# A change to a kernel

A Trainium2 kernel in Tile. Each change is traced through the code before it is run; then its result is given, and at the end why.

## The inputs

From the reference program:

~~~python
kernel_name = 'mk_sandwich_d2_jaxref_r8_d8c273'
~~~

The reference program's inputs, by name, type and shape:

~~~text
L0_attn_x: float32 [4, 1024, 128]
L0_attn_time_decay: float32 [128]
L0_attn_time_first: float32 [128]
L0_attn_time_shift: float32 [1, 1, 128]
L0_attn_Wk: float32 [128, 128]
L0_attn_Wv: float32 [128, 128]
L0_attn_Wr: float32 [128, 128]
L0_attn_Wck: float32 [512, 128]
L0_attn_Wcv: float32 [128, 512]
L0_attn_Wcr: float32 [128, 128]
L0_attn_ln1_w: float32 [128]
L0_attn_ln1_b: float32 [128]
L0_attn_ln2_w: float32 [128]
L0_attn_ln2_b: float32 [128]
L0_ffn_w_gate: float32 [16, 128]
L0_ffn_w1_e: float32 [16, 64, 128]
L0_ffn_w3_e: float32 [16, 64, 128]
L0_ffn_w2_e: float32 [16, 128, 64]
L0_ffn_w1_s: float32 [128, 128]
L0_ffn_w3_s: float32 [128, 128]
L0_ffn_w2_s: float32 [128, 128]
L1_attn_Wq: float32 [128, 128]
L1_attn_Wk: float32 [128, 128]
L1_attn_Wv: float32 [128, 128]
L1_attn_Wbeta: float32 [128, 32]
L1_attn_bbeta: float32 [32]
L1_attn_Wo: float32 [128, 128]
L1_attn_bo: float32 [128]
L1_attn_ln_gamma: float32 [128]
L1_attn_ln_beta: float32 [128]
L1_ffn_attn_norm_w: float32 [128]
L1_ffn_ffn_norm_w: float32 [128]
L1_ffn_wq: float32 [128, 128]
L1_ffn_wk: float32 [32, 128]
L1_ffn_wv: float32 [32, 128]
L1_ffn_wo: float32 [128, 128]
L1_ffn_gate_w: float32 [8, 128]
L1_ffn_expert_w: float32 [8, 128, 128]
~~~

## The kernel

This version passes the check below. Parts that the changes do not touch are left out, as marked.

~~~python
from collections import deque
from contextlib import ExitStack
import numpy as np
import concourse.bass as bass
import concourse.tile as tile
from concourse import mybir
from concourse.masks import make_causal_mask, make_identity
from concourse._compat import with_exitstack
FP = mybir.dt.float32
BF = mybir.dt.bfloat16
AF = mybir.ActivationFunctionType
ALU = mybir.AluOpType
AX = mybir.AxisListType
PSUM = bass.MemoryType.PSUM
P = 128
NB = 4
T = 1024
CH = 512
NH = T // CH
NBLK = T // P
# ... lines 21 to 25 left out
VI = {n: i for i, n in enumerate(VECS)}
def r3(ap, a):
    return ap.rearrange("p (a b) -> p a b", a=a)
@with_exitstack
def sandwich(ctx: ExitStack, tc: tile.TileContext, x, vecs, cmats, rope, wa, wb, wc, wd, out):
# ... lines 31 to 39 stand in the diff
    center, mean, selden = (cm[:, i * P : (i + 1) * P] for i in range(3))
    into = r3(cm[:, 3 * P :], 2)
# ... lines 42 to 46 left out
    xT = [const.tile([P, T], FP, name=f"xT{b}") for b in range(NB)]
    means = const.tile([P, NB, NBLK], FP, name="means")
# ... lines 49 to 57 left out
    wbt = pb.tile([P, 3 * 1024 + 3 * 128 + 16], FP, name="wbt")
# ... lines 59 to 68 left out
    eps5 = filled(1e-5, "eps5")
# ... lines 70 to 72 left out
    class Room:
        def __init__(self, pool, stage, bufs, sbuf=None, own=""):
            self.pool, self.stage, self.bufs, self.sbuf, self.own = pool, stage, bufs, sbuf, own
        def __call__(self, shape, name, dt=FP):
            return self.pool.tile(shape, dt, tag="mm" + self.stage, name=name, bufs=self.bufs)
        def scratch(self, tag, shape=(P, CH), bufs=2):
            return self.sbuf.tile(list(shape), FP, tag=tag + self.own, name=tag, bufs=bufs)
    def chunk(h):
        return slice(h * CH, (h + 1) * CH)
    def rstd(var, eps, scale=1.0, to=None):
        r = var if to is None else to
        nc.scalar.activation(r, var, AF.Ln, bias=eps, scale=scale)
        nc.scalar.activation(r, r, AF.Exp, scale=-0.5)
        return r
    def mean_square(pp, src, bias=0.0):
# ... lines 88 to 93 stand in the diff
        nc.scalar.activation(dst, dst, AF.Ln, bias=one)
        nc.scalar.activation(dst, dst, AF.Exp, scale=-1.0)
    def project(pp, lhsT, rhs, name):
        ps = pp([P, CH], name)
        nc.tensor.matmul(ps, lhsT=lhsT, rhs=rhs, start=True, stop=True)
        return ps
    def topk(vals, nb, n_e, k, restart, pool):
# ... lines 101 to 106 stand in the diff
        nc.vector.tensor_tensor(sel, vals, thr, op=ALU.is_gt)
# ... lines 108 to 113 stand in the diff
        flat = "p n e -> p (n e)"
        nc.vector.tensor_tensor_scan(
# ... lines 116 to 121 stand in the diff
        return sel
    def restarts(nb, n_e, pool, name):
# ... lines 124 to 127 left out
    def normalized(w, nb, n_e, plus, pool):
        s = pool.tile([P, nb, 1], FP, name="wsum")
        nc.vector.tensor_reduce(s, w, AX.X, ALU.add)
# ... lines 131 to 133 left out
        nc.vector.tensor_mul(w, w, s.to_broadcast([P, nb, n_e]))
    nfirst = const.tile([P, 1], FP, name="nfirst")
    nc.gpsimd.tensor_scalar_mul(nfirst, vec("time_first"), -1.0)
    def stage_a(b, pp):
# ... lines 138 to 141 left out
        x1 = buf("x1", (P, T))
        h2 = buf("h2", (P, T + 1))
# ... lines 144 to 152 left out
        def keep(t, which, h):
            if h + 1 < NH:
                nc.gpsimd.tensor_copy(carry[:, which : which + 1], t[:, CH : CH + 1])
        def sigmoid_steps(dst, src, plus=0.0):
            nc.vector.tensor_scalar(dst, src, plus, -41.0, ALU.add, ALU.max)
# ... lines 158 to 162 left out
        for h in range(NH):
# ... lines 164 to 172 left out
            pt = pp([P, CH], "x_t")
# ... lines 174 to 177 left out
            var = mean_square(pp, xT[b][:, c])
            yield
            rs = rstd(var, eps5, to=pp.scratch("rs"))
# ... lines 181 to 241 left out
            var = mean_square(pp, pc_)
            yield
            rs = rstd(var, eps5, to=pp.scratch("rs"))
# ... lines 245 to 250 left out
        for h in range(NH):
# ... lines 252 to 261 left out
            for j in range(4):
                kc = pa.tile([P, CH], FP, tag="kc", name="kc", bufs=4)
                nc.scalar.activation(kc, project(pp, wat[:, 3 + j, :], xx2, "kc_ps"), AF.Relu)
                nc.scalar.activation(kc, kc, AF.Square)
                kcs.append(kc)
# ... lines 267 to 270 left out
            yield from later_r
# ... lines 272 to 274 left out
            pc_ = project(pp, center, rc, "ln_c")
            var = mean_square(pp, pc_)
            yield
            rs = rstd(var, eps5, to=pp.scratch("rs"))
            yield
            nc.vector.tensor_mul(rc, pc_, rs)
            nc.gpsimd.tensor_add(xT[b][:, c], xT[b][:, c], rc)
            yield
    tri = pb.tile([P, 4, 4], FP, name="tri")
# ... lines 284 to 286 left out
    restart16 = restarts(NBLK, 16, pb, "restart16")
    w1 = r3(wbt[:, 0:1024], 8)
    w3 = r3(wbt[:, 1024:2048], 8)
    w2 = r3(wbt[:, 2048:3072], 8)
    w1s, w3s, w2s = (wbt[:, 3072 + i * P : 3072 + (i + 1) * P] for i in range(3))
    wgate = wbt[:, 3456:3472]
    def centered(w3d, n, pool, name):
        m = pool.tile([P, n, 1], FP, name=name, bufs=1)
        nc.vector.tensor_reduce(m, w3d, AX.X, ALU.add)
        nc.vector.tensor_scalar_mul(m, m, 1.0 / P)
        nc.gpsimd.tensor_sub(w3d, w3d, m.to_broadcast([P, n, P]))
    centered(w2, 8, pb, "w2mean")
    centered(w2s.unsqueeze(1), 1, pb, "w2smean")
    ready_b = {}
    def gates_b(b, pp):
# ... lines 302 to 311 stand in the diff
        for n in range(NBLK):
# ... lines 313 to 330 stand in the diff
        nc.vector.tensor_tensor(second, hi[:, :, 0], hi[:, :, 1], op=ALU.min)
        other = pb.tile([P, NBLK * 4], FP, name="other")
# ... lines 333 to 338 stand in the diff
        gt = pb.tile(shape, FP, name="gt")
        nc.vector.tensor_tensor(gt, theirs, mine, op=ALU.is_gt)
        ge = pb.tile(shape, FP, name="ge")
# ... lines 342 to 347 stand in the diff
        masked = pb.tile([P, NBLK, 16], FP, name="masked")
# ... lines 349 to 355 stand in the diff
        for h in range(NH):
# ... lines 357 to 404 stand in the diff
    wrot = const.tile([P, 2, P], FP, name="wrot", bufs=1)
    for i in range(2):
        src = wqk[i].rearrange("p (h a d) -> p h a d", a=2, d=4)
        dst = wrot[:, i, :].rearrange("p (h a d) -> p h a d", a=2, d=4)
        nc.gpsimd.tensor_copy(dst[:, :, 0, :], src[:, :, 1, :])
        nc.gpsimd.tensor_copy(dst[:, :, 1, :], src[:, :, 0, :])
    wbrep = const.tile([P, 2, P], FP, name="wbrep", bufs=1)
    for c in range(2):
        nc.gpsimd.tensor_copy(
            wbrep[:, c, :].rearrange("p (h d) -> p h d", d=8),
            wbeta[:, :, c : c + 1].to_broadcast([P, 16, 8]),
        )
    centered(wo_c.unsqueeze(1), 1, const, "womean")
# ... lines 418 to 420 left out
    with tc.tile_pool(name="pp0", bufs=1, space=PSUM) as pp0:
        for i, name in enumerate(("bo", "ln_beta")):
            ps = pp0.tile([P, 1], FP, name="less_ps", bufs=1)
            nc.tensor.matmul(ps, lhsT=center, rhs=vec(name), start=True, stop=True)
            nc.vector.tensor_copy(less[:, i : i + 1], ps)
    bo_c, beta_c = less[:, 0:1], less[:, 1:2]
    rope3 = rope.rearrange("p (a t) -> p a t", a=2)
    LAG = 8
# ... lines 429 to 442 stand in the diff
                return pc.tile([P, CH], FP, tag=f"st{i}", name=f"st{i}")
            tags = ["qs", "st0", "qs", "st1", "qs", "beta0", "qs", "st0", "qs", "st1", "beta1", "phi0"]
            tag = tags[own["n"] % len(tags)]
            own["n"] += 1
            return pc.tile([P, CH], FP, tag=tag, name=f"st{i}", bufs={"qs": 5, "st0": 2, "st1": 2}.get(tag, 1))
        behind_c = pc.tile([P, 2, 9], FP, tag="behind_c", name="behind_c")
        for h in range(NH):
            c = chunk(h)
            n2 = pc.tile([P, CH], FP, tag="n2", name="n2", bufs=1)
            if banks is None:
                phi = [pc.tile([P, CH], FP, tag=f"phi{i}", name=f"phi{i}", bufs=1) for i in range(2)]
                beta = [pc.tile([P, CH], FP, tag=f"beta{i}", name=f"beta{i}", bufs=1) for i in range(2)]
            else:
                phi = [
                    banks.tile([P, CH], FP, tag="q", name="q_phi"),
# ... lines 458 to 465 stand in the diff
            nc.vector.tensor_mul(n2, xT[b][:, c], rs)
            yield
            pv = project(pp, wv_c, n2, "v_ps")
            yield
            v = pc.tile([P, CH], FP, tag="o", name="v")
            nc.scalar.copy(v, pv)
            yield
            rows = dram.tile([P, CH], FP, tag="v", name="v_rows")
            nc.sync.dma_start(out=rows, in_=v)
            by_e = rows.rearrange("(h e) t -> e h t", e=8)
# ... lines 476 to 487 stand in the diff
                    pbt = beta[i]
                    nc.tensor.matmul(pbt, lhsT=wbrep[:, i, :], rhs=n2, start=True, stop=True)
                yield
                nc.gpsimd.tensor_add(u, u, w)
                nc.vector.tensor_scalar(beta[i], pbt, vec(f"bbeta{i}"), -41.0, ALU.add, ALU.max)
                yield
                nc.vector.tensor_scalar_min(w, u, 0.0)
                nc.scalar.activation(beta[i], beta[i], AF.Exp, scale=-1.0)
                nc.scalar.activation(beta[i], beta[i], AF.Ln, bias=one)
                yield
                nc.scalar.activation(w, w, AF.Exp)
                nc.scalar.activation(beta[i], beta[i], AF.Exp, scale=-1.0)
                yield
                nc.vector.scalar_tensor_tensor(phi[i], u, 0.0, w, op0=ALU.max, op1=ALU.add)
# ... lines 502 to 504 left out
            order = [8, 0, 1, 2, 3, 4, 5, 6, 7]
            values, kvs, sts, sums_e = {}, {8: k}, {}, {}
            def fetch(e):
                values[e] = pc.tile([P, CH], FP, tag="vrep", name="vrep", bufs=3)
                nc.sync.dma_start(out=values[e], in_=by_e[e].unsqueeze(1).to_broadcast([16, 8, CH]))
            def keyed(e):
                kvs[e] = pc.tile([P, CH], FP, tag="kv", name="kv")
                nc.gpsimd.tensor_mul(kvs[e], values.pop(e), k)
            def scan(e, i):
# ... lines 514 to 516 left out
                nc.vector.tensor_tensor_scan(
                    sts[e][i], beta[i], kvs[e], before if h else 0.0, op0=ALU.mult, op1=ALU.add,
                )
            def add(e):
                s0, s1 = sts.pop(e)
                if h + 1 < NH:
                    for i, st in enumerate((s0, s1)):
                        nc.scalar.copy(behind_c[:, i, e : e + 1], st[:, CH - 1 : CH])
                if banks is None:
                    sums_e[e] = [pc.tile([P, CH], FP, tag="qs", name="qs", bufs=5)]
                    nc.gpsimd.tensor_add(sums_e[e][0], s0, s1)
                else:
                    sums_e[e] = [s0, s1]
# ... lines 530 to 535 left out
            for n, e in enumerate(order + [None, None, None]):
# ... lines 537 to 545 left out
                if 1 <= n <= len(order):
                    add(order[n - 1])
                yield
                if 2 <= n <= len(order) + 1:
                    times_q(order[n - 2])
                yield
                if n == 3:
                    den = pp([P, CH], "den_ps")
                    parts = sums_e.pop(8)
                    for m, s_ in enumerate(parts):
                        nc.tensor.matmul(den, lhsT=selden, rhs=s_, start=(m == 0), stop=(m == len(parts) - 1))
                    yield
                    qz = pc.tile([P, CH], FP, tag="qz", name="qz", bufs=1)
                    nc.scalar.activation(qz, den, AF.Ln, bias=eps6)
                    nc.scalar.activation(qz, qz, AF.Exp, scale=-1.0)
                if n in ((7, 11) if banks is None else (6, 10)):
                    part = n // 8
                    pn = pp([P, CH], "num_ps")
                    four = [sums_e.pop(4 * part + e4) for e4 in range(4)]
                    for m in range(len(four[0])):
                        for e4 in range(4):
                            nc.tensor.matmul(
                                pn[32 * e4 : 32 * e4 + 32, :], lhsT=into[:, part, :], rhs=four[e4][m],
# ... lines 569 to 571 left out
                    o = pc.tile([P, CH], FP, tag="o", name="o")
                    nc.vector.tensor_mul(o, pn, qz)
                    os.append(o)
            yield
            po = pp([P, CH], "o_ps")
# ... lines 577 to 583 stand in the diff
            rs = rstd(var, eps5)
            yield
            nc.vector.tensor_mul(hh, hh, rs)
# ... lines 587 to 593 stand in the diff
            rs = rstd(var, eps5)
            yield
            nc.vector.tensor_mul(ho, ho, rs)
            yield
# ... lines 598 to 603 stand in the diff
    pp_c = ctx.enter_context(tc.tile_pool(name="pp1c", bufs=1, space=PSUM))
    banks_b, banks_a, banks_q = ExitStack(), ExitStack(), ExitStack()
    pp_b = banks_b.enter_context(tc.tile_pool(name="pp1b", bufs=1, space=PSUM))
    pp_a = banks_a.enter_context(tc.tile_pool(name="pp1a", bufs=1, space=PSUM))
    SIDE, BEHIND = 3, 12
    rooms_a = [Room(pp_a, "a", 3, pa, f"_{i}") for i in range(SIDE)]
    room_b = Room(pp_b, "b", 3, pb)
    running, waiting = [], list(range(NB))
    count = 0
    while running or waiting:
        if waiting and (len(running) == 0 or (len(running) < SIDE and count >= BEHIND)):
            b = waiting.pop(0)
            running.append(stage_a(b, rooms_a[b % SIDE]))
            count = 0
        running = [g for g in running if not next(g, True)]
        count += 1
    banks_a.close()
# ... lines 621 to 639 stand in the diff
    nc.gpsimd.tensor_copy(identb, ident)
    later = pk.tile([P, 4, P], BF, name="later")
# ... lines 642 to 644 left out
        nc.gpsimd.tensor_copy(later[:, k, :], m)
    wv_d, wo_d, wgate_d = wdt[:, 160:192], wdt[:, 192:320], wdt[:, 320:328]
# ... lines 647 to 659 stand in the diff
    moving = deque()
    now, due = [0], []
    def later_on(ticks, fn):
        due.append((now[0] + ticks, fn))
    def heads(b, h):
        c = chunk(h)
        if h == 0:
            vas[b] = pe.tile([P, NBLK, 4, 32], FP, tag="va", name="va")
# ... lines 668 to 674 stand in the diff
        n3 = n3s[b, h] = pe.tile([P, CH], FP, tag="n3", name="n3", bufs=4)
        a = pe.tile([P, CH], FP, tag="a", name="a", bufs=1)
        var = yield from mean_square_steps(room_f, xT[b][:, c])
        rs = rstd(var, eps5, to=room_f.scratch("rs"))
        both = rstd(var, eps11, scale=1.0 + 1e-6)
        yield
        nc.gpsimd.tensor_mul(n3, xT[b][:, c], rs)
# ... lines 682 to 701 stand in the diff
            nc.tensor.matmul(pv[:, j, :], lhsT=a[:, j * P : (j + 1) * P], rhs=wv_d, start=True, stop=True)
        yield
# ... lines 704 to 728 stand in the diff
        ms = pe.tile([P, 2, 16], FP, tag="ms", name="ms", bufs=3)
        def late(h0):
            sc = to_max([P, CH], "sm")
            view = r3(sc[:, : in_bank * n_s], in_bank)
# ... lines 733 to 739 stand in the diff
                view[:, :, n_s - P :], lhsT=identb, rhs=later[:, :in_bank, :], start=False, stop=True,
                skip_group_check=True,
            )
# ... lines 743 to 749 stand in the diff
            left = pe.tile([P, 16], FP, tag="ml", name="ml", bufs=3)
            top = ms[:, 0]
            if half:
# ... lines 753 to 757 left out
            def turned():
                pm = to_max([48, P], "m_ps", BF)
                nc.tensor.transpose(pm, mp.rearrange("p i h -> p (i h)"), identb)
                def kept():
                    mt = pe.tile([48, P], BF, tag="mt", name="mt", bufs=3)
                    nc.vector.tensor_copy(mt, pm)
                    def placed():
                        for k in range(3):
                            nc.sync.dma_start(
                                out=qr[KROWS + k : KROWS + k + 1, :, tb], in_=mt[16 * k : 16 * k + 16, :]
                            )
                    later_on(3, placed)
                later_on(1, kept)
            later_on(5, turned)
        units = [lambda h0=h0: late(h0) for h0 in range(0, 16, in_bank)]
        if half:
# ... lines 774 to 781 stand in the diff
                if (j, g) == (0, 0):
                    pavs[b, i] = pp([P, CH], "av")
                nc.tensor.matmul(
                    pavs[b, i][32 * g : 32 * g + 32, :], lhsT=va[:, j, g, :], rhs=pr, start=(j == 0), stop=(j == i),
                )
            if j == i:
                later_on(1, finish)
# ... lines 789 to 798 stand in the diff
                nc.gpsimd.affine_select(
                    out=every, in_=every, compare_op=ALU.is_ge, fill=0.0, base=0,
# ... lines 801 to 825 stand in the diff
        yield from wait_for_it()
        nc.scalar.activation(den, den, AF.Ln)
        nc.scalar.activation(den, den, AF.Exp, scale=-1.0)
        yield
        yield
        nc.gpsimd.tensor_mul(num, num, den)
# ... lines 832 to 838 stand in the diff
    def experts(b, h):
        yield from wait_for_it()
        yield from project_out(b, h)
# ... lines 842 to 860 stand in the diff
        yield
        nc.scalar.activation(lg, lg, AF.Exp)
        yield
        yield
        nc.vector.tensor_mul(sel, sel, lg)
        normalized(sel, 4, 8, 0.0, pd)
# ... lines 867 to 877 stand in the diff
        row = dram.tile([8, CH], FP, tag="row", name="row")
        nc.sync.dma_start(out=row, in_=comb)
# ... lines 880 to 912 stand in the diff
        yield
# ... lines 914 to 924 stand in the diff
        nc.sync.dma_start(
            out=out[b, h * CH : (h + 1) * CH, :].rearrange("(n p) c -> p n c", p=P), in_=last,
# ... lines 927 to 929 left out
    blocks = [(b, i) for b in range(NB) for i in range(NBLK)]
    def units_of(n):
        first = weighted(*blocks[n])
# ... lines 933 to 941 stand in the diff
            yield u
            while done < len(second) and (done + 1) * len(first) <= (k + 1) * len(second):
                yield second[done]
# ... lines 945 to 957 stand in the diff
    def advance():
        if next(coming, True):
            owed[0] = -1.0e9
    def tick():
        now[0] += 1
        while due and min(due, key=lambda d: d[0])[0] <= now[0]:
# ... lines 964 to 966 left out
        if moving and next(moving[0], True):
            moving.popleft()
        owed[0] += PER_TICK
        if owed[0] >= 1.0:
            owed[0] -= 1.0
            advance()
        owed[1] = min(owed[1] + PER_TICK_BEHIND, 1.0)
        if behind_it and owed[1] >= 1.0:
            owed[1] -= 1.0
            if next(behind_it[0], True):
# ... lines 977 to 1011 stand in the diff
        while held:
            held[0][0]()
            tick()
        while due or behind_it:
            tick()
def _constants():
# ... lines 1018 to 1026 left out
    freq = np.arange(T, dtype=np.float32)[:, None] * inv.astype(np.float32)[None, :]
    cos, sin = np.cos(freq).T, np.sin(freq).T
    rope = np.zeros((P, 2, T), np.float32)
# ... lines 1030 to 1033 left out
def _arrays(i):
# ... lines 1035 to 1045 left out
    def rows(w):
        return w.reshape(-1, P, w.shape[1]).transpose(1, 0, 2).reshape(P, -1)
    wa = [a[L0 + "Wk"].T, a[L0 + "Wv"].T, a[L0 + "Wr"].T, a[L0 + "Wck"].T, rows(a[L0 + "Wcv"].T), a[L0 + "Wcr"].T]
# ... lines 1049 to 1065 left out
def kernel(**inputs):
# ... lines 1067 to 1070 left out
    for name, a in _arrays(inputs).items():
        a = np.ascontiguousarray(a)
        arrays[f"in_{name}_dram"] = a
        args.append(nc.dram_tensor(f"in_{name}_dram", a.shape, mybir.dt.from_np(a.dtype), kind="ExternalInput").ap())
# ... lines 1075 to 1079 left out
~~~

## The check

Each version is built for the chip and then run in the instruction-level simulator with its race detector on. The run must end, and the outputs must be finite and agree with the reference within bounds. A version can fail by a data race, a semaphore race, a deadlock, NaN or inf, wrong values, a read of memory that it has not written, or a refusal by the build. The simulator fills memory that was never written with NaN and refuses most reads of bytes that still belong to an earlier tile. Tile gives a tile its slot at its first write; tiles of one tag take their slots in the order in which the code first writes them, while other ready work may be reordered; a deadlock over slots is found when the kernel is built.

## Change 1, to the kernel above

~~~diff
--- before.py
+++ after.py
@@ -31,9 +31,9 @@
     nc = tc.nc
     const = ctx.enter_context(tc.tile_pool(name="const", bufs=1))
     dram = ctx.enter_context(tc.tile_pool(name="dram", bufs=2, space=bass.MemoryType.DRAM))
-    for_a, for_b = ExitStack(), ExitStack()
+    for_a = ExitStack()
     pa = for_a.enter_context(tc.tile_pool(name="pa", bufs=1, side="left"))
-    pb = for_b.enter_context(tc.tile_pool(name="pb", bufs=1, side="right"))
+    pb = ctx.enter_context(tc.tile_pool(name="pb", bufs=1, side="right"))
     nc.scalar.preload_act_table_set("natural_log_exp_and_others")
     cm = const.tile([P, 3 * P + 64], FP, name="cm")
     nc.sync.dma_start(out=cm, in_=cmats)
@@ -88,6 +88,13 @@
         sq = pp.scratch("rs")
         nc.scalar.activation(sq, src, AF.Square, bias=bias)
         return project(pp, mean, sq, "ln_v")
+    def mean_square_steps(pp, src):
+        sq = pp.scratch("rs")
+        nc.scalar.activation(sq, src, AF.Square)
+        yield
+        ps = project(pp, mean, sq, "ln_v")
+        yield
+        return ps
     def sigmoid(dst, src, plus=0.0):
         nc.vector.tensor_scalar(dst, src, plus, -41.0, ALU.add, ALU.max)
         nc.scalar.activation(dst, dst, AF.Exp, scale=-1.0)
@@ -101,6 +108,7 @@
         v8 = pool.tile([P, nb, 8], FP, name="v8")
         for n in range(nb):
             nc.vector.max(out=v8[:, n, :], in_=vals[:, n, :])
+        yield
         shape = [P, nb, n_e]
         thr = v8[:, :, k - 1 : k].to_broadcast(shape)
         sel = pool.tile(shape, FP, name="sel")
@@ -108,6 +116,7 @@
         eq = pool.tile(shape, FP, name="eq")
         nc.vector.tensor_tensor(eq, vals, thr, op=ALU.is_equal)
         left = pool.tile([P, nb, 1], FP, name="left")
+        yield
         nc.vector.tensor_reduce(left, sel, AX.X, ALU.add)
         nc.vector.tensor_scalar(left, left, -1.0, float(k), ALU.mult, ALU.add)
         nth = pool.tile(shape, FP, name="nth")
@@ -116,6 +125,7 @@
             nth.rearrange(flat), restart.rearrange(flat), eq.rearrange(flat), 0.0,
             op0=ALU.mult, op1=ALU.add,
         )
+        yield
         nc.vector.tensor_tensor(nth, nth, left.to_broadcast(shape), op=ALU.is_le)
         nc.vector.tensor_mul(eq, eq, nth)
         nc.vector.tensor_add(sel, sel, eq)
@@ -302,10 +312,10 @@
         n1 = []
         ready_b[b] = n1, dram.tile([16, 8, T], FP, tag="rows", name="rows")
         for h in range(NH):
-            var = mean_square(pp, xT[b][:, chunk(h)])
-            yield
+            var = yield from mean_square_steps(pp, xT[b][:, chunk(h)])
             rs = rstd(var, eps5)
-            n1.append(pb.tile([P, CH], FP, tag="n1", name="n1", bufs=3))
+            yield
+            n1.append(pb.tile([P, CH], FP, tag="n1", name="n1", bufs=2))
             nc.vector.tensor_mul(n1[h], xT[b][:, chunk(h)], rs)
             yield
         pg = pp([P, NBLK, 16], "gate_ps")
@@ -313,18 +323,23 @@
             nc.tensor.matmul(
                 pg[:, n, :], lhsT=n1[n // 4][:, n % 4 * P : (n % 4 + 1) * P], rhs=wgate, start=True, stop=True
             )
-        yield
+            if n % 4 == 3:
+                yield
         s = pb.tile([P, NBLK, 16], FP, name="s")
         nc.vector.tensor_scalar_max(s, pg, -87.0)
+        yield
         nc.scalar.activation(s, s, AF.Exp, scale=-1.0)
+        yield
         nc.vector.tensor_scalar_add(s, s, 1.0)
         nc.vector.reciprocal(s, s)
+        yield
         pairs = s.rearrange("p n (a b) -> p (n a) b", b=2)
         hi = pb.tile([P, NBLK * 4, 2], FP, name="hi")
         lo = pb.tile([P, NBLK * 4, 2], FP, name="lo")
         flat = "p a b -> p (a b)"
         nc.vector.tensor_max(hi.rearrange(flat), pairs[:, :, 0], pairs[:, :, 1])
         nc.vector.tensor_tensor(lo.rearrange(flat), pairs[:, :, 0], pairs[:, :, 1], op=ALU.min)
+        yield
         best = pb.tile([P, NBLK * 4], FP, name="best")
         nc.vector.tensor_max(best, hi[:, :, 0], hi[:, :, 1])
         second = pb.tile([P, NBLK * 4], FP, name="second")
@@ -333,6 +348,7 @@
         nc.vector.tensor_max(other, lo[:, :, 0], lo[:, :, 1])
         nc.vector.tensor_max(second, second, other)
         nc.vector.tensor_add(best, best, second)
+        yield
         shape = [P, NBLK, 4, 4]
         mine = r3(best, NBLK).unsqueeze(3).to_broadcast(shape)
         theirs = r3(best, NBLK).unsqueeze(2).to_broadcast(shape)
@@ -342,6 +358,7 @@
         nc.vector.tensor_tensor(ge, theirs, mine, op=ALU.is_equal)
         nc.vector.tensor_mul(ge, ge, tri.unsqueeze(1).to_broadcast(shape))
         nc.vector.tensor_add(gt, gt, ge)
+        yield
         allowed = pb.tile([P, NBLK, 4], FP, name="allowed")
         nc.vector.tensor_reduce(allowed, gt, AX.X, ALU.add)
         nc.vector.tensor_single_scalar(allowed, allowed, 2.0, op=ALU.is_lt)
@@ -349,7 +366,8 @@
         m4 = masked.rearrange("p n (g e) -> p n g e", g=4)
         a4 = allowed.unsqueeze(3).to_broadcast(shape)
         nc.vector.tensor_mul(m4, s.rearrange("p n (g e) -> p n g e", g=4), a4)
-        sel = topk(masked, NBLK, 16, 4, restart16, pb)
+        sel = yield from topk(masked, NBLK, 16, 4, restart16, pb)
+        yield
         nc.vector.tensor_mul(sel, sel, s)
         normalized(sel, NBLK, 16, 1e-6, pb)
         yield
@@ -357,48 +375,60 @@
             pt = pp([16, CH], "comb_ps")
             for j in range(4):
                 nc.tensor.transpose(pt[:, j * P : (j + 1) * P], sel[:, h * 4 + j, :], ident)
-            comb = pb.tile([16, CH], FP, tag="comb", name="comb")
+            yield
+            comb = pb.tile([16, CH], FP, tag="gate", name="comb", bufs=3)
             nc.scalar.copy(comb, pt)
+            yield
             nc.sync.dma_start(
                 out=ready_b[b][1][:, :, chunk(h)], in_=comb.unsqueeze(1).to_broadcast([16, 8, CH])
             )
             yield
-    def stage_b(b, pp):
-        n1, rows = ready_b.pop(b)
-        pairs_of = rows.rearrange("(c e) k t -> c (e k) t", e=2)
-        for h in range(NH):
-            c = chunk(h)
-            py = pp([P, CH], "y_ps")
-            hid = []
-            def add_up(last):
-                w, a = hid.pop(0)
-                nc.tensor.matmul(py, lhsT=w, rhs=a, start=(w is w2s), stop=last)
-            for j in [8, 0, 1, 2, 3, 4, 5, 6, 7]:
-                shared = j == 8
-                pgate = project(pp, w1s if shared else w1[:, j, :], n1[h], "g_ps")
-                pup = project(pp, w3s if shared else w3[:, j, :], n1[h], "u_ps")
-                a = pb.tile([P, CH], FP, tag="hid", name="hid", bufs=4)
-                nc.vector.tensor_scalar_max(a, pgate, -41.0)
-                g = pb.tile([P, CH], FP, tag="g", name="g", bufs=2)
-                nc.scalar.activation(g, a, AF.Exp, scale=-1.0)
+    def gate_of(b, h, j):
+        gate = pb.tile([P, CH], FP, tag="gate", name="gate", bufs=3)
+        rows = ready_b[b][1].rearrange("(c e) k t -> c (e k) t", e=2)
+        nc.sync.dma_start(out=gate, in_=rows[j][:, chunk(h)].unsqueeze(1).to_broadcast([16, 8, CH]))
+        return gate
+    def stage_b(b, h, pp, bank_y):
+        n1, c = ready_b[b][0][h], chunk(h)
+        order = [8, 0, 1, 2, 3, 4, 5, 6, 7]
+        py = bank_y([P, CH], "y")
+        pgs, pups, acts, sigs = {}, {}, {}, {}
+        gates = {j: gate_of(b, h, j) for j in range(3)}
+        for n in range(len(order) + 3):
+            if n < len(order):
+                j = order[n]
+                pgs[n] = project(pp, w1s if j == 8 else w1[:, j, :], n1, "g_ps")
+            if n - 1 in acts:
+                g = sigs[n - 1] = pb.tile([P, CH], FP, tag="g", name="g", bufs=2)
+                nc.scalar.activation(g, acts[n - 1], AF.Exp, scale=-1.0)
                 nc.scalar.activation(g, g, AF.Ln, bias=one)
                 nc.scalar.activation(g, g, AF.Exp, scale=-1.0)
-                nc.vector.tensor_mul(a, pup, a)
-                if not shared:
-                    gate = pb.tile([P, CH], FP, tag="gate", name="gate", bufs=3)
-                    nc.sync.dma_start(out=gate, in_=pairs_of[j][:, c].unsqueeze(1).to_broadcast([16, 8, CH]))
-                    nc.gpsimd.tensor_mul(a, a, gate)
-                nc.vector.tensor_mul(a, a, g)
-                hid.append((w2s if shared else w2[:, j, :], a))
-                if len(hid) > 2:
-                    add_up(False)
-                yield
-            add_up(False)
-            add_up(True)
-            rs = rstd(mean_square(pp, py), eps5, to=pp.scratch("rs"))
-            nc.vector.tensor_mul(rs, py, rs)
-            nc.gpsimd.tensor_add(xT[b][:, c], xT[b][:, c], rs)
-            yield
+                nc.vector.tensor_mul(acts[n - 1], pups.pop(n - 1), acts[n - 1])
+            if n - 2 in sigs:
+                nc.vector.tensor_mul(acts[n - 2], acts[n - 2], sigs.pop(n - 2))
+            yield
+            if n < len(order):
+                acts[n] = pb.tile([P, CH], FP, tag="hid", name="hid", bufs=4)
+                nc.vector.tensor_scalar_max(acts[n], pgs.pop(n), -41.0)
+                pups[n] = project(pp, w3s if j == 8 else w3[:, j, :], n1, "u_ps")
+            if n >= 2 and n - 1 < len(order):
+                nc.gpsimd.tensor_mul(acts[n - 1], acts[n - 1], gates.pop(order[n - 1]))
+                if order[n - 1] + 3 < 8:
+                    gates[order[n - 1] + 3] = gate_of(b, h, order[n - 1] + 3)
+            if n >= 3:
+                j_ = order[n - 3]
+                nc.tensor.matmul(
+                    py, lhsT=w2s if j_ == 8 else w2[:, j_, :], rhs=acts.pop(n - 3),
+                    start=(n == 3), stop=(n - 3 == len(order) - 1),
+                )
+            yield
+        var = yield from mean_square_steps(pp, py)
+        rs = rstd(var, eps5, to=pp.scratch("rs"))
+        yield
+        nc.vector.tensor_mul(rs, py, rs)
+        yield
+        nc.gpsimd.tensor_add(xT[b][:, c], xT[b][:, c], rs)
+        yield
     wqk = [wct[:, i * P : (i + 1) * P] for i in range(2)]
     wv_c, wo_c = wct[:, 2 * P : 3 * P], wct[:, 3 * P : 4 * P]
     wbeta = wct[:, 4 * P :].rearrange("p (h c) -> p h c", c=2)
@@ -429,14 +459,7 @@
     def wait_for_it():
         for _ in range(LAG):
             yield
-    def mean_square_steps(pp, src):
-        sq = pp.scratch("rs")
-        nc.scalar.activation(sq, src, AF.Square)
-        yield
-        ps = project(pp, mean, sq, "ln_v")
-        yield
-        return ps
-    def stage_c(b, pp, banks=None):
+    def stage_c(b, pp, banks=None, then=None):
         own = {"n": 0}
         def state(i):
             if banks is None:
@@ -458,8 +481,9 @@
                     pc.tile([P, CH], FP, tag="phi1", name="phi1", bufs=1),
                 ]
                 beta = [banks.tile([P, CH], FP, tag=f"beta{i}", name=f"beta{i}_ps") for i in range(2)]
-            turn = pc.tile([P, 2, CH], FP, tag="turn", name="turn", bufs=1)
-            nc.sync.dma_start(out=turn, in_=rope3[:, :, c])
+            turn = [pc.tile([P, CH], FP, tag="vrep", name=f"turn{i}", bufs=3) for i in range(2)]
+            for i in range(2):
+                nc.sync.dma_start(out=turn[i], in_=rope3[:, i, c])
             var = yield from mean_square_steps(pp, xT[b][:, c])
             rs = rstd(var, eps5)
             yield
@@ -476,12 +500,12 @@
             for i in range(2):
                 straight = project(pp, wqk[i], n2, "qk_ps")
                 yield
-                u = pc.tile([P, CH], FP, tag="u", name="u", bufs=1)
-                w = pc.tile([P, CH], FP, tag="w", name="w", bufs=1)
-                nc.vector.tensor_mul(u, straight, turn[:, 0, :])
+                u = pc.tile([P, CH], FP, tag="kv", name="u")
+                w = pc.tile([P, CH], FP, tag="kv", name="w")
+                nc.vector.tensor_mul(u, straight, turn[0])
                 turned = project(pp, wrot[:, i, :], n2, "rot_ps")
                 yield
-                nc.vector.tensor_mul(w, turned, turn[:, 1, :])
+                nc.vector.tensor_mul(w, turned, turn[1])
                 if banks is None:
                     pbt = project(pp, wbrep[:, i, :], n2, "beta_ps")
                 else:
@@ -577,7 +601,7 @@
             for i in range(2):
                 nc.tensor.matmul(po, lhsT=wo_c, rhs=os[i], start=(i == 0), stop=(i == 1))
             yield
-            hh = pc.tile([P, CH], FP, tag="u", name="hh", bufs=1)
+            hh = pc.tile([P, CH], FP, tag="kv", name="hh")
             nc.vector.scalar_tensor_tensor(hh, po, bo_c, n2, op0=ALU.add, op1=ALU.add)
             yield
             var = yield from mean_square_steps(pp, hh)
@@ -587,7 +611,7 @@
             yield
             pg = project(pp, gcenter, hh, "g_ps")
             yield
-            ho = pc.tile([P, CH], FP, tag="w", name="ho", bufs=1)
+            ho = pc.tile([P, CH], FP, tag="kv", name="ho")
             nc.scalar.activation(ho, pg, AF.Identity, bias=beta_c)
             yield
             var = yield from mean_square_steps(pp, ho)
@@ -598,6 +622,8 @@
             yield
             nc.gpsimd.tensor_add(xT[b][:, c], xT[b][:, c], ho)
             yield
+            if then is not None:
+                yield from then(b, h)
     def whole(steps):
         for _ in steps:
             pass
@@ -621,19 +647,14 @@
     for_a.close()
     pc = ctx.enter_context(tc.tile_pool(name="pc", bufs=2, side="left", reuse_waits="tile"))
     room_c = Room(pp_c, "c", 2, pc)
-    def experts_b(b):
-        ahead = gates_b(b + 1, room_b) if b + 1 < NB else iter(())
-        for n, _ in enumerate(stage_b(b, room_b)):
-            if n in (3, 5) or 10 < n < 18:
-                next(ahead, None)
-        whole(ahead)
     pp_q = banks_q.enter_context(tc.tile_pool(name="pp1q", bufs=1, space=PSUM, reuse_waits="tile"))
     whole(gates_b(0, room_b))
-    experts_b(0)
+    for h in range(NH):
+        whole(stage_b(0, h, room_b, room_b))
     whole(stage_c(0, room_c, pp_q))
     pk = ctx.enter_context(tc.tile_pool(name="pk", bufs=1, side="left", reuse_waits="tile"))
     pe = ctx.enter_context(tc.tile_pool(name="pe", bufs=2, side="left", reuse_waits="tile"))
-    room_f = room_c
+    room_f, room_m = room_c, Room(pp_c, "c", 2, pb)
     wdt = pk.tile([P, 128 + 32 + 32 + 128 + 8], FP, name="wdt")
     nc.sync.dma_start(out=wdt, in_=wd[:, 0:328])
     identb = pk.tile([P, P], BF, name="identb")
@@ -647,13 +668,16 @@
     restart8 = restarts(4, 8, pk, "restart8")
     QSCALE = float(1.0 / np.sqrt(8).astype(np.float32))
     KROWS, ROWS = 72, 75
-    keys_r = [pk.tile([P, NH, 4, CH], BF, name=f"keys_r{i}") for i in range(2)]
+    keys_r = [pk.tile([P, 4, CH], BF, name=f"keys_r{i}") for i in range(3)]
     for kr in keys_r:
         nc.gpsimd.memset(kr[64:128], -1.0)
     def parts3(dst, src):
         nc.gpsimd.tensor_sub(src, src, dst[:, 0])
         nc.gpsimd.tensor_copy(dst[:, 1], src)
         nc.gpsimd.tensor_sub(dst[:, 2], src, dst[:, 1])
+    def keys_of(b, h):
+        return keys_r[(b * NH + h) % 3]
+    QT = 2 * P
     n3s, qrs, vas, drams, sums, pavs = {}, {}, {}, {}, {}, {}
     held = deque()
     behind_it = deque()
@@ -668,7 +692,7 @@
             nc.gpsimd.memset(vas[b], 0.0)
             nc.gpsimd.memset(vas[b][:, :, :, 8:9], 1.0)
             drams[b] = (
-                dram.tile([NH, 3, P, CH], BF, tag="dq", name="dq"),
+                dram.tile([T // QT, 3, P, QT], BF, tag="dq", name="dq"),
                 dram.tile([NH, 3, 32, CH], BF, tag="dk", name="dk"),
             )
         dq, dk = drams[b]
@@ -682,20 +706,22 @@
         nc.vector.scalar_tensor_tensor(a, xT[b][:, c], vec("attn_norm_w"), both, op0=ALU.mult, op1=ALU.mult)
         yield
         for w, n, scale, to, name in (
-            (wdt[:, 128:160], 32, 1.0, dk, "k"), (wdt[:, 0:128], P, QSCALE, dq, "q"),
+            (wdt[:, 128:160], 32, 1.0, [dk[h]], "k"), (wdt[:, 0:128], P, QSCALE, [dq[2 * h], dq[2 * h + 1]], "q"),
         ):
             ps = room_f([n, CH], name + "_ps")
             nc.tensor.matmul(ps, lhsT=w, rhs=a, start=True, stop=True)
             yield
             whole_ = pe.tile([n, CH], FP, tag="whole", name=name + "w", bufs=1)
-            part = pe.tile([n, 3, CH], BF, tag="part", name=name + "p", bufs=2)
+            part = pe.tile([n, 3, CH], BF, tag="part", name=name + "p", bufs=1)
             nc.scalar.activation(part[:, 0], ps, AF.Copy, scale=scale)
             nc.scalar.activation(whole_, ps, AF.Copy, scale=scale)
             yield
             parts3(part, whole_)
             yield
             yield
-            nc.sync.dma_start(out=to[h].rearrange("i p t -> p i t"), in_=part)
+            for n_, to_ in enumerate(to):
+                of_ = slice(n_ * CH // len(to), (n_ + 1) * CH // len(to))
+                nc.sync.dma_start(out=to_.rearrange("i p t -> p i t"), in_=part[:, :, of_])
             yield
         pv = room_f([P, 4, 32], "v_ps")
         for j in range(4):
@@ -704,25 +730,28 @@
         for j in range(4):
             nc.vector.tensor_copy(vas[b][:, h * 4 + j, :, 0:8], r3(pv[:, j, :], 4))
         yield
-    def spread(b, h):
-        dq, dk = drams[b]
-        kr = keys_r[b % 2]
-        qr = qrs[b, h] = pe.tile([P, 16, CH], BF, tag="qr", name="qr")
+    def spread_keys(b, h):
         for i in range(3):
             for j in range(3):
-                rows = slice(3 * i + j, KROWS, 9)
                 nc.sync.dma_start(
-                    out=kr[rows, h].rearrange("r g t -> r (g t)"),
-                    in_=dk[h, j].rearrange("(d g) t -> d (g t)", d=8),
+                    out=keys_of(b, h)[3 * i + j : KROWS : 9].rearrange("r g t -> r (g t)"),
+                    in_=drams[b][1][h, j].rearrange("(d g) t -> d (g t)", d=8),
                 )
+            yield
+    def spread_queries(b, n):
+        qr = qrs[b, n] = pe.tile([P, 16, QT], BF, tag="qr", name="qr", bufs=3)
+        for i in range(3):
+            for j in range(3):
                 nc.sync.dma_start(
-                    out=qr[rows].rearrange("r h t -> r (h t)"),
-                    in_=dq[h, i].rearrange("(d h) t -> d (h t)", d=8),
+                    out=qr[3 * i + j : KROWS : 9].rearrange("r h t -> r (h t)"),
+                    in_=drams[b][0][n, i].rearrange("(d h) t -> d (h t)", d=8),
                 )
-                yield
+                if j < 2:
+                    yield
+            yield
     def maxima(b, i):
-        qr, kr = qrs[b, i // 4], keys_r[b % 2]
-        tb = slice(i % 4 * P, (i % 4 + 1) * P)
+        qr = qrs[b, i // 2]
+        tb = slice(i % 2 * P, (i % 2 + 1) * P)
         half = i // 4
         n_s = (i % 4 + 1) * P
         in_bank = CH // n_s
@@ -733,7 +762,7 @@
             for k in range(in_bank):
                 h = h0 + k
                 nc.tensor.matmul(
-                    view[:, k, :], lhsT=qr[0:KROWS, h, tb], rhs=kr[0:KROWS, half, h // 4, 0:n_s],
+                    view[:, k, :], lhsT=qr[0:KROWS, h, tb], rhs=keys_of(b, half)[0:KROWS, h // 4, 0:n_s],
                     start=(k == 0), stop=False, skip_group_check=True,
                 )
             nc.tensor.matmul(
@@ -743,7 +772,9 @@
             nc.vector.tensor_reduce(ms[:, 0, h0 : h0 + in_bank], view, AX.X, ALU.max)
         def early(h):
             sc = to_max([P, CH], "sm")
-            nc.tensor.matmul(sc, lhsT=qr[0:KROWS, h, tb], rhs=kr[0:KROWS, 0, h // 4, :], start=True, stop=True)
+            nc.tensor.matmul(
+                sc, lhsT=qr[0:KROWS, h, tb], rhs=keys_of(b, 0)[0:KROWS, h // 4, :], start=True, stop=True
+            )
             nc.vector.tensor_reduce(ms[:, 1, h : h + 1], sc, AX.X, ALU.max)
         def rows():
             mp = pe.tile([P, 3, 16], BF, tag="mp", name="mp", bufs=3)
@@ -774,8 +805,9 @@
             units += [lambda h=h: early(h) for h in range(16)]
         return units + [rows]
     def weighted(b, i):
-        qr, kr, va = qrs[b, i // 4], keys_r[b % 2], vas[b]
-        tb = slice(i % 4 * P, (i % 4 + 1) * P)
+        qr, va = qrs[b, i // 2], vas[b]
+        tb = slice(i % 2 * P, (i % 2 + 1) * P)
+        ta = slice(i % 4 * P, (i % 4 + 1) * P)
         def products():
             for _ in range(4):
                 j, g, pr = held.popleft()[1:]
@@ -789,10 +821,10 @@
         def unit(j, g):
             sc = scores([P, CH], "sc")
             nc.tensor.matmul(
-                sc, lhsT=kr[0:ROWS, j // 4, g, j % 4 * P : (j % 4 + 1) * P], rhs=qr[0:ROWS, 4 * g : 4 * g + 4, tb],
+                sc, lhsT=keys_of(b, j // 4)[0:ROWS, g, j % 4 * P : (j % 4 + 1) * P], rhs=qr[0:ROWS, 4 * g : 4 * g + 4, tb],
                 start=True, stop=True,
             )
-            pr = pd.tile([P, CH], FP, tag="pr", name="pr", bufs=10)
+            pr = pd.tile([P, CH], FP, tag="pr", name="pr", bufs=9)
             nc.scalar.activation(pr, sc, AF.Exp)
             if j == i:
                 every = r3(pr, 4)
@@ -801,25 +833,25 @@
                     pattern=[[0, 4], [1, P]], channel_multiplier=-1,
                 )
             held.append((products, j, g, pr))
-            if len(held) > 7:
+            if len(held) > 6:
                 held[0][0]()
         def finish():
-            av = pd.tile([P, CH], FP, tag="avs", name="av_sb")
+            av = pd.tile([P, CH], FP, tag="avs", name="av_sb", bufs=1)
             nc.scalar.copy(av, pavs.pop((b, i)))
             if i % 4 == 0:
-                sums[b, i // 4] = dram.tile([4, 4, 9, CH], FP, tag="sums", name="sums")
+                sums[b, i // 4] = dram.tile([4, 4, 9, CH], FP, tag="sums", name="sums", bufs=4)
             to = sums[b, i // 4].rearrange("g r d t -> g d r t")
             def stored():
                 for g in range(4):
-                    nc.sync.dma_start(out=to[g][:, :, tb], in_=r3(av[32 * g : 32 * g + 9, :], 4))
+                    nc.sync.dma_start(out=to[g][:, :, ta], in_=r3(av[32 * g : 32 * g + 9, :], 4))
                 if i % 4 == 3:
                     behind_it.append(experts(b, i // 4))
             later_on(4, stored)
         return [lambda j=j, g=g: unit(j, g) for j in range(i + 1) for g in range(4)]
     def project_out(b, h):
         n3, of = n3s[b, h], sums.pop((b, h))
-        num = pd.tile([P, CH], FP, tag="share", name="num", bufs=3)
-        den = pd.tile([P, CH], FP, tag="every", name="den", bufs=4)
+        num = pb.tile([P, CH], FP, tag="hid", name="num", bufs=4)
+        den = pb.tile([P, CH], FP, tag="gate", name="den", bufs=3)
         heads_of = of.rearrange("g r d t -> (g r) d t")
         nc.sync.dma_start(out=den, in_=heads_of[:, 8:9].to_broadcast([16, 8, CH]))
         nc.sync.dma_start(out=num, in_=heads_of[:, 0:8])
@@ -832,7 +864,7 @@
         yield
         yield
         yield
-        po = room_f([P, CH], "wo_ps")
+        po = room_m([P, CH], "wo_ps")
         nc.tensor.matmul(po, lhsT=wo_d, rhs=num, start=True, stop=True)
         nc.vector.tensor_add(n3, po, n3)
         yield
@@ -842,19 +874,19 @@
         c = chunk(h)
         hT = n3s[b, h]
         n4 = pd.tile([P, CH], FP, tag="n4", name="n4", bufs=1)
-        var = yield from mean_square_steps(room_f, hT)
+        var = yield from mean_square_steps(room_m, hT)
         rs = rstd(var, eps6)
         yield
         nc.vector.scalar_tensor_tensor(n4, hT, vec("ffn_norm_w"), rs, op0=ALU.mult, op1=ALU.mult)
         yield
-        pg = room_f([P, 4, 8], "gate_ps")
+        pg = room_m([P, 4, 8], "gate_ps")
         for n in range(4):
             nc.tensor.matmul(pg[:, n, :], lhsT=n4[:, n * P : (n + 1) * P], rhs=wgate_d, start=True, stop=True)
         yield
         lg = pd.tile([P, 4, 8], FP, name="lg")
         nc.vector.tensor_copy(lg, pg)
         yield
-        sel = topk(lg, 4, 8, 2, restart8, pd)
+        sel = yield from topk(lg, 4, 8, 2, restart8, pd)
         top = pd.tile([P, 4, 1], FP, name="top")
         nc.vector.tensor_reduce(top, lg, AX.X, ALU.max)
         nc.vector.tensor_sub(lg, lg, top.to_broadcast([P, 4, 8]))
@@ -867,11 +899,11 @@
         yield
         yield
         yield
-        pt = room_f([8, CH], "comb_ps")
+        pt = room_m([8, CH], "comb_ps")
         for n in range(4):
             nc.tensor.transpose(pt[:, n * P : (n + 1) * P], sel[:, n, :], ident)
         yield
-        comb = pd.tile([8, CH], FP, tag="last", name="comb", bufs=1)
+        comb = pb.tile([8, CH], FP, tag="gate", name="comb", bufs=3)
         nc.scalar.copy(comb, pt)
         yield
         yield
@@ -880,33 +912,33 @@
         yield
         gates = []
         def spread_gate():
-            every = pd.tile([P, CH], FP, tag="every", name="every", bufs=4)
+            every = pb.tile([P, CH], FP, tag="gate", name="every", bufs=3)
             nc.sync.dma_start(out=every, in_=row[len(gates)].partition_broadcast(P))
             gates.append(every)
-        for e in range(4):
+        for e in range(3):
             spread_gate()
         yield from wait_for_it()
-        y = room_f([P, CH], "y")
+        y = room_y([P, CH], "y")
         nc.tensor.matmul(y, lhsT=center, rhs=hT, start=True, stop=False)
         shares = []
         def weigh():
-            shares.append(pd.tile([P, CH], FP, tag="share", name="share", bufs=3))
+            shares.append(pb.tile([P, CH], FP, tag="hid", name="share", bufs=4))
             nc.gpsimd.tensor_mul(shares[-1], n4, gates[len(shares) - 1])
-        weigh()
-        yield
-        weigh()
-        yield
+        for _ in range(2):
+            weigh()
+            spread_gate()
+            yield
         for e in range(8):
-            if 1 <= e < 5:
-                spread_gate()
             if e < 6:
                 weigh()
+            if len(gates) < 8:
+                spread_gate()
             yield
             nc.tensor.matmul(y, lhsT=wexp[:, e, :], rhs=shares[e], start=False, stop=(e == 7))
             yield
         nc.scalar.copy(n4, y)
         yield
-        var = yield from mean_square_steps(room_f, n4)
+        var = yield from mean_square_steps(room_m, n4)
         rs = rstd(var, eps5)
         yield
         nc.vector.tensor_mul(n4, n4, rs)
@@ -914,11 +946,11 @@
         nc.gpsimd.tensor_add(n4, n4, xT[b][:, c])
         yield
         yield
-        px = room_f([P, 4, P], "x_t")
+        px = room_m([P, 4, P], "x_t")
         for j in range(4):
             nc.tensor.transpose(px[:, j, :], n4[:, j * P : (j + 1) * P], ident)
         yield
-        last = pd.tile([P, 4, P], FP, tag="last", name="last", bufs=1)
+        last = pb.tile([P, 4, P], FP, tag="g", name="last", bufs=2)
         nc.vector.tensor_add(last, px, means[:, b, h * 4 : h * 4 + 4].unsqueeze(2).to_broadcast([P, 4, P]))
         for _ in range(4):
             yield
@@ -933,9 +965,9 @@
         second = []
         if n + AHEAD < len(blocks):
             b, i = blocks[n + AHEAD]
-            assert (b, i // 4) in qrs
             while moving:
                 whole(moving.popleft())
+            assert (b, i // 2) in qrs
             second = maxima(b, i)
         done = 0
         for k, u in enumerate(first):
@@ -945,13 +977,18 @@
                 done += 1
         yield from second[done:]
     ready = set()
+    def headed(b, h):
+        yield from heads(b, h)
+        ready.add((b, h))
     def front():
         for b in range(1, NB):
-            if b >= 2:
-                yield from stage_c(b, room_f)
-            for h in range(NH):
-                yield from heads(b, h)
-                ready.add((b, h))
+            yield from stage_c(b, room_f, then=headed)
+    def experts16(b):
+        if b not in ready_b:
+            yield from gates_b(b, room_m)
+        for h in range(NH):
+            if (b, h) not in ready_16:
+                yield from stage_b(b, h, room_m, room_y)
     coming = front()
     PER_TICK, PER_TICK_BEHIND = 0.5, 0.85
     owed = [0.0, 0.0]
@@ -977,35 +1014,45 @@
                 behind_it.popleft()
     for h in range(NH):
         whole(heads(0, h))
-        whole(spread(0, h))
-    for b in range(1, NB):
-        experts_b(b)
-    whole(stage_c(1, room_c, pp_q))
+        whole(spread_keys(0, h))
+        for n in range(2 - h):
+            whole(spread_queries(0, n + 2 * h))
+    ready_16 = {(1, 0)}
+    whole(gates_b(1, room_b))
+    whole(stage_b(1, 0, room_b, room_b))
     banks_q.close()
     banks_b.close()
-    for_b.close()
     pd = ctx.enter_context(tc.tile_pool(name="pd", bufs=2, side="right", reuse_waits="tile"))
-    pm, ps, pav = (
-        ctx.enter_context(tc.tile_pool(name="pp2" + n, bufs=1, space=PSUM, reuse_waits="tile")) for n in "msd"
+    pm, ps, pav, py_ = (
+        ctx.enter_context(tc.tile_pool(name="pp2" + n, bufs=1, space=PSUM, reuse_waits="tile")) for n in "msdy"
     )
-    to_max, scores, pp = Room(pm, "m", 3), Room(ps, "s", 2), Room(pav, "d", 1)
+    to_max, scores, pp, room_y = Room(pm, "m", 2), Room(ps, "s", 2), Room(pav, "d", 1), Room(py_, "y", 1)
     wexp = pd.tile([P, 8, P], FP, name="wexp", bufs=1)
     nc.sync.dma_start(out=wexp, in_=wd[:, 328:].rearrange("p (e o) -> p e o", e=8))
     centered(wexp, 8, pd, "wmean")
     with tc.manual_schedule():
+        for b in range(1, NB):
+            behind_it.append(experts16(b))
         for n in range(AHEAD):
             for u in maxima(*blocks[n]):
                 u()
                 tick()
         for n, (b, i) in enumerate(blocks):
-            if i == 0 and b:
-                while (b, 1) not in ready:
+            if i == 0:
+                while (b, 1) not in ready and b:
                     advance()
-                later_on(8, lambda b=b: moving.append(spread(b, 1)))
+                if b:
+                    later_on(6, lambda b=b: moving.append(spread_keys(b, 1)))
+                    later_on(6, lambda b=b: moving.append(spread_queries(b, 2)))
+            if i == 2:
+                later_on(4, lambda b=b: moving.append(spread_queries(b, 3)))
             if i == 5 and b + 1 < NB:
                 while (b + 1, 0) not in ready:
                     advance()
-                moving.append(spread(b + 1, 0))
+                moving.append(spread_keys(b + 1, 0))
+                moving.append(spread_queries(b + 1, 0))
+            if i == 6 and b + 1 < NB:
+                later_on(4, lambda b=b: moving.append(spread_queries(b + 1, 1)))
             for u in units_of(n):
                 u()
                 tick()
~~~

### Trace

1. Hunks, in order.
- `pb` moves from `for_b` to `ctx`, so it stays open to the end.
- `mean_square_steps` moves up; `topk` becomes a generator with three yields.
- `gates_b` gains yields, `n1` goes to 2 buffers, and `comb` takes tag "gate".
- `stage_b` now handles one half. It is pipelined over `pgs`, `pups`, `acts`, `sigs` and `gates`, and accumulates in `bank_y`.
- `stage_c`: `turn` takes tag "vrep", `u`/`w`/`hh`/`ho` take tag "kv", and there is a `then` hook.
- `keys_r` becomes three tiles of one half each. `qr` becomes quarter tiles with 3 buffers, and `dq` is laid out by quarter.
- `experts` moves buffers into `pb`, and its PSUM goes through `room_m` and `room_y`.
- The main schedule runs `experts16` through `behind_it`. PSUM pools become m 2, s 2, d 1, y 1.

2. `stage_b` by hand, 12 trips.
- n=0: `pgs[0]`, yield, `acts[0]`, `pups[0]`.
- n=1: `pgs[1]`, then `sigs[0]`, and `acts[0]` times `pups[0]`. The gate line needs n>=2, so the shared expert (8) gets no gate.
- n=2: `acts[0]` times `sigs.pop(0)`; `acts[1]` times `gates.pop(0)`, then gate 3 is fetched.
- n=3: `py` starts with `order[0]`=8.
- n=9: `sigs[8]`; `acts[8]` times gate 7.
- n=10: `acts[8]` times `sigs.pop(8)`, product 7.
- n=11: product 8 with stop.
Each of the nine terms gets its sigmoid, its gate if routed, and one matmul. The values agree with the removed loop.

3. Slots of `stage_b`. "hid" holds `acts` n to n-3 before the pop, which is 4 of 4. "g" holds `sigs[n-1]` and `sigs[n-2]`, 2 of 2. For "gate", 3 are loaded, and each later fetch follows the multiply that consumes the oldest. The test `order[n - 1] + 3 < 8` stops at gate 7. In `room_b` there are three banks: `py`, `pgs[n]`, `pups[n-1]`. All fit.

4. Is `topk` still called as a function anywhere? Both printed callers use `yield from`, so `sel` receives the returned tile. Both run inside `behind_it` or in the prologue, never interleaved with each other.

5. `turn` in "vrep", 3 buffers: two tiles, last read by `nc.vector.tensor_mul(w, turned, turn[1])` at i=1. `fetch` is defined after that, so no fetch precedes the last read. "kv" has the pool's two buffers. `u` and `w` end at the `phi[i]` operation. 38 text follows What `k` is stands in left-out lines.

6. Quarter queries. `dq[2*h]` and `dq[2*h+1]` receive columns 0:256 and 256:512 of `part`. The prologue spreads n=0,1 after `heads(0,0)` and n=2 after `heads(0,1)`, so each source is written first. That fills 3 slots.
- (0,3) is spread from i=2 into the slot of blocks 0,1, already issued.
- (1,0) at i=5 replaces blocks 2,3.
- (1,1) from i=6 replaces blocks 4,5.
- (1,2) from the next i=0 replaces blocks 6,7.
No slot request precedes its last reader. `ROWS` 72 to 74 come from `placed`, and `tb` now counts modulo 2 while `ta` keeps modulo 4 for `sums`. Both match their tiles' widths.

7. Does `assert (b, i // 2) in qrs` hold? `AHEAD` is in left-out lines. The old assert ran before `moving` was drained, and (b+1,0) was only appended at i=5; so the passing code needs `AHEAD` of at most 2. With 2, block 6 is asked at i=4, after i=2 scheduled (b,3). Block (b+1,0) is asked at i=6, and (b+1,2) at the next i=0. Each is met, since `moving` is now drained first.

8. Keys: (0,0)->0, (0,1)->1, (1,0)->2, (1,1)->0, (2,0)->1. Tile 0 is rewritten from b=1, i=0, after block (0,7) was issued. Tile 1 is rewritten at b=1, i=5. Row 72 up keeps the -1 of `memset(kr[64:128], -1.0)`, since the DMAs stop at `KROWS`.

9. Does `stage_c(b)` read `xT[b]` before `stage_b` has updated it? Nothing in the code guards this, only the pace. `stage_b(1,0)` is done in the prologue. `stage_b(1,1)` takes about 29 steps at 0.85 per tick, or 35 ticks. `stage_c(1)` reaches its second half only after its whole first half and `heads(1,0)`, over 80 steps at 0.5 per tick. The first forced `advance` is at block 5, over 100 ticks in, and stops at ready (1,0). `experts16(2)` needs about 85 steps more, done near tick 140. `stage_c(2)` follows (1,1), which is forced only at block 8, near tick 300. The order holds with margin.

10. Delayed `experts`: `n3` has 4 buffers, so `heads(2,0)` needs `experts(0,0)` past its last read of `hT`, in the `y` matmul. `experts16(3)` ends near tick 240 and `experts(0,0)` about 100 ticks later. `heads(2,0)` is forced near tick 450. This holds.

11. `experts` tags: "gate" gives `den`, then `comb`, then three gates, and each `spread_gate` follows a `weigh`. "hid" holds at most three shares. `last` in "g" has the same 2 KiB. `avs` with one buffer: `stored` comes 4 ticks after `finish`, and the next `finish` is more than 4 units on. `held` peaks at 7 of 9 `pr`.

12. PSUM in the manual section. 2+2+2+1+1 = 8 banks. "mmm" at 2: one `pm` across ticks plus one `sc` read at once. "mmc" at 2 is shared by front and behind. `stage_b` holds `pups[n-1]` over a yield while the front may hold `straight`. Then `pgs[n]` asks for a third, before the line `tensor_mul(acts[n - 1], pups.pop(n - 1), acts[n - 1])`. Is that a cycle? The matmul on TensorE waits for that VectorE multiply. The multiply needs the finished `pups[n-1]`, and `acts[n-1]` after a ScalarE Exp, neither of which needs the waiting matmul. The engines have separate instruction streams, as the Trainium skill's architecture page says, so the multiply proceeds and frees the bank. It would be a deadlock only if `manual_schedule` placed slots strictly in code order over all engines; no printed line shows that.

13. Engine rules: each new VectorE multiply has at most one PSUM input, as the PSUM page of the Trainium skill requires. The GpSimd multiplies take only SBUF (`acts`, `gates`, `n4`).

14. Space: `pb` staying adds roughly 40 KiB. `qr`, `keys_r`, `part`, `share`, `every`, `last`, `turn`, `u`, `w`, `pr` and `avs` give back about the same. The total cannot be formed from the printed lines.

15. Weighing. No certain fault is found. The riskiest new access is `pgs[n]` in the two shared "mmc" banks, closed by the `tensor_mul` that frees `pups[n-1]` without TensorE. A build-time slot deadlock there ranks first among the remaining doubts, then SBUF space. The forecast is a pass.

Verdict before the run: it passes the check (chance of passing: 64 in 100).

### Result

The version deadlocked.

~~~text
DeadlockException: Deadlock detected!
Tile n3_6712 (needed by I-6757, InstTensorTensor from kernel.py::705) is waiting for a slot of tag 'n3' (without tag= or offset=, a tile's tag is its name) of pool 'pe' (bufs=4); all of that tag's slots are held by n3_2113, n3_2185, n3_3978, n3_5375.
Tile qp_6779 (needed by I-6780, InstActivation from kernel.py::716) is waiting for a slot of tag 'part' of pool 'pe' (bufs=1); all of that tag's slots are held by kp_6769.
If the tiles on a line above must be live at the same time, raise bufs= for their tag or give some of them another tag.
  line 1123, in kernel: with tile.TileContext(nc) as tc:
~~~

## Trying a fix

`n3_6712` is the fifth `n3`, that of `heads(2, 0)`. Its four slots hold (0,0), (0,1), (1,0), (1,1); the first is free only after `experts(0, 0)` reads `hT` in the `y` matmul. Later GpSimd work, `parts3` for `kp_6769` among it, is queued behind I-6757; ScalarE then waits at I-6780 for the `part` slot, and matmuls ahead of that `y` matmul wait for ScalarE, so neither side moves. The `part` line likely follows: `kp_6769` needs `parts3` on the same blocked queue. Steps 9 and 10 used 0.85 step per tick, but `min(owed[1] + PER_TICK_BEHIND, 1.0)` cuts 1.7 to 1.0 and subtraction leaves 0: one step in two ticks. The change put `experts16(1)` to `(3)`, roughly 195 steps, ahead, so that read falls near tick 500 against about 450 for `n3`. The queue needs more steps. A rate of 1.0 survives the cap; a fifth `n3` would cost space and leave the backlog.

~~~diff
--- before.py
+++ after.py
@@ -991,5 +991,5 @@
                 yield from stage_b(b, h, room_m, room_y)
     coming = front()
-    PER_TICK, PER_TICK_BEHIND = 0.5, 0.85
+    PER_TICK, PER_TICK_BEHIND = 0.5, 1.0
     owed = [0.0, 0.0]
     def advance():
~~~

One step per tick puts the last read of the first `n3` near tick 250 to 300, well before the fifth request, and `stage_b` also finishes earlier before `stage_c`. No tile or byte is added. The front and the queue now interleave differently in the two `mmc` banks, but the holder's VectorE reader still needs no later matmul. Left-out yields make the counts approximate, and a second slot or race fault may have been hidden. Chance of passing: 77 in 100.

The patched version passed the check.

The pass bears out that pacing set the order; one step per tick leaves no shortage of slots that the check finds. It does not test the tick counts, which rest partly on left-out lines, and the patched version was not run on a chip. The patch cures the fault with no added wait, but nothing enforces the order. It gives up the written 0.85; raising the cap of 1.0 would have kept it.

## Why change 1 failed

Under `manual_schedule` a tile's request must not stand ahead, in its engine's order, of work on which the release of its slot depends, directly or through the waits of other engines. Releasing work on another engine may come later in the code if it waits for nothing behind the request. The message shows such a request waiting for ever, not being moved. Before the change the cap and the four buffers were the same, but `behind_it` held only `experts`, so the first of them began without a backlog. The order was, and still is, kept by pacing alone.

On a chip. The build stops while the instructions are being ordered, so no program exists and nothing reaches a chip.

The trace in hindsight. Step 10 reached the place and closed it wrongly: "`experts16(3)` ends near tick 240 and `experts(0,0)` about 100 ticks later. `heads(2,0)` is forced near tick 450." It took `PER_TICK_BEHIND` as the rate without running `tick()`. By the printed yields the three jobs take 29 + 85 + 85 = 199 steps, so at one step in two ticks they end near tick 398.

It also took the forced time as the earliest. The front advances every second tick unforced, and its printed yields, roughly 210, put the fifth request at about tick 420, later if the left-out lines of `stage_c` yield too. The try's "about 450 for `n3`" took over the forced time.

Step 9 has the same rate error: 29 steps take 58 ticks, and `experts16(2)` ends near tick 228, not 140. Its order still appears to hold, since `stage_c(2)` starts near 296 or later. In the patched version `experts16(2)` ends near tick 114, which widens that margin.

Step 15 ranked the "mmc" banks first. The message names no PSUM tag, and the patched version passes with those two banks still shared.

To carry over. When work is queued ahead of the job that frees a slot in a hand-paced schedule, run the pacing counter for a few ticks, cap included, and compare the release with the earliest request for that slot, forced or not.
